# Reordering the scalar, tensor and vector engine work within a tile period of the GNN and MoE kernel (message activations, router and hidden matmuls, hidden_lo)

A Trainium2 kernel in raw Bass, reviewed for correctness before it was run.

## The reference

~~~python
import numpy as np
import jax
import jax.numpy as jnp
def _softmax(x, axis=-1):
    return jax.nn.softmax(x, axis=axis)
def _gelu(x):
    return jax.nn.gelu(x, approximate=True)
def _silu(x):
    return jax.nn.silu(x)
def _sigmoid(x):
    return jax.nn.sigmoid(x)
def _layernorm(x, axis=-1, eps=1e-05):
    m = jnp.mean(x, axis=axis, keepdims=True)
    v = jnp.var(x, axis=axis, keepdims=True)
    return (x - m) / jnp.sqrt(v + eps)
def _scatter_add(tgt, idx, src, axis=0):
    return tgt.at[idx].add(src)
def _segment_sum(src, seg, n):
    return jax.ops.segment_sum(src, seg, n)
kernel_name = 'mk_gnn_ffn_d1_gnn_r32_49109c'
def setup_inputs(seed: int=0):
    np.random.seed(seed)
    _w = jnp.asarray
    def _rec_inputs():
        import jax
        import jax.numpy as jnp
        _gk = jax.random.key(seed)
        x = -8.776e-05 + 1 * jax.random.normal(jax.random.fold_in(_gk, 1), (10000, 512), jnp.float32)
        src = jax.random.randint(jax.random.fold_in(_gk, 2), (10000,), 0, 10000, jnp.int32)
        dst = jnp.minimum((10000 * jax.random.uniform(jax.random.fold_in(_gk, 3), (10000,)) ** 2.0).astype(jnp.int32), 9999)
        _o = jnp.argsort(dst, stable=True)
        src = src[_o]
        dst = dst[_o]
        return (x, src, dst)
    x, src, dst = _rec_inputs()
    def _L0_gnn_setup():
        import jax, jax.numpy as jnp
        import numpy as np
        N_NODES = 10000
        IN_FEAT = 512
        OUT_FEAT = 512
        N_EDGES = 5000
        key = jax.random.key(seed)
        kx, kw, ks, kd = jax.random.split(key, 4)
        x = jax.random.normal(kx, (N_NODES, IN_FEAT), dtype=jnp.float32)
        fan_in, fan_out = (2 * IN_FEAT, OUT_FEAT)
        limit = float(np.sqrt(6.0 / (fan_in + fan_out)))
        w = jax.random.uniform(kw, (OUT_FEAT, 2 * IN_FEAT), dtype=jnp.float32, minval=-limit, maxval=limit)
        src = jax.random.randint(ks, (N_EDGES,), 0, N_NODES, dtype=jnp.int32)
        dst = jax.random.randint(kd, (N_EDGES,), 0, N_NODES, dtype=jnp.int32)
        edge_index = jnp.stack([src, dst], axis=0)
        return {'x': x, 'w': w, 'edge_index': edge_index}
    _L0_gnn_all = _L0_gnn_setup()
    _L0_gnn_in = {k: v for k, v in _L0_gnn_all.items() if k in ('w',)}
    del _L0_gnn_all
    def _L0_ffn_setup():
        import jax, jax.numpy as jnp
        import numpy as np
        B, T, D, F, E, K = (8, 1024, 512, 64, 8, 2)
        def _moe_forward(x, Wr, br, W1, b1, W2, b2):
            Bx, Tx, Dx = x.shape
            xf = x.reshape(-1, Dx)
            logits = xf @ Wr + br
            probs = jax.nn.softmax(logits, axis=-1)
            vals, idx = jax.lax.top_k(probs, K)
            cw = (jax.nn.one_hot(idx, E, dtype=x.dtype) * vals[..., None]).sum(axis=1)
            def body(acc, params):
                W1e, b1e, W2e, b2e, cwe = params
                h = jax.nn.relu(xf @ W1e + b1e)
                y = h @ W2e + b2e
                return (acc + cwe[:, None] * y, None)
            out, _ = jax.lax.scan(body, jnp.zeros_like(xf), (W1, b1, W2, b2, cw.T))
            return out.reshape(Bx, Tx, Dx)
        key = jax.random.key(seed)
        k0, k1, k2, k3 = jax.random.split(key, 4)
        s_d = 1.0 / np.sqrt(D)
        s_f = 1.0 / np.sqrt(F)
        return {'x': jax.random.normal(k0, (B, T, D), jnp.float32), 'Wr': jax.random.uniform(k1, (D, E), jnp.float32, -s_d, s_d), 'br': jnp.zeros((E,), jnp.float32), 'W1': jax.random.uniform(k2, (E, D, F), jnp.float32, -s_d, s_d), 'b1': jnp.zeros((E, F), jnp.float32), 'W2': jax.random.uniform(k3, (E, F, D), jnp.float32, -s_f, s_f), 'b2': jnp.zeros((E, D), jnp.float32)}
    _L0_ffn_all = _L0_ffn_setup()
    _L0_ffn_in = {k: v for k, v in _L0_ffn_all.items() if k in ('Wr', 'br', 'W1', 'b1', 'W2', 'b2')}
    del _L0_ffn_all
    return {'x': x, 'src': src, 'dst': dst, 'L0_gnn_w': _L0_gnn_in['w'], 'L0_ffn_Wr': _L0_ffn_in['Wr'], 'L0_ffn_br': _L0_ffn_in['br'], 'L0_ffn_W1': _L0_ffn_in['W1'], 'L0_ffn_b1': _L0_ffn_in['b1'], 'L0_ffn_W2': _L0_ffn_in['W2'], 'L0_ffn_b2': _L0_ffn_in['b2']}
def reference(x, src, dst, L0_gnn_w, L0_ffn_Wr, L0_ffn_br, L0_ffn_W1, L0_ffn_b1, L0_ffn_W2, L0_ffn_b2):
    import jax
    import jax.numpy as jnp
    def _L0_gnn_ref(x, w, edge_index):
        import jax, jax.numpy as jnp
        import numpy as np
        N_NODES = 10000
        IN_FEAT = 512
        OUT_FEAT = 512
        N_EDGES = 5000
        src, dst = (edge_index[0], edge_index[1])
        msgs = x[src]
        summed = jax.ops.segment_sum(msgs, dst, num_segments=x.shape[0])
        deg = jax.ops.segment_sum(jnp.ones_like(dst, dtype=x.dtype), dst, num_segments=x.shape[0])
        neighbor_mean = summed / jnp.maximum(deg, 1.0)[:, None]
        message = jnp.concatenate([x, neighbor_mean], axis=-1)
        weighted = jnp.einsum('of,nf->no', w, message)
        return jax.nn.relu(weighted)
    def _L0_ffn_ref(x, Wr, br, W1, b1, W2, b2):
        import jax, jax.numpy as jnp
        import numpy as np
        B, T, D, F, E, K = (8, 1024, 512, 64, 8, 2)
        def _moe_forward(x, Wr, br, W1, b1, W2, b2):
            Bx, Tx, Dx = x.shape
            xf = x.reshape(-1, Dx)
            logits = xf @ Wr + br
            probs = jax.nn.softmax(logits, axis=-1)
            vals, idx = jax.lax.top_k(probs, K)
            cw = (jax.nn.one_hot(idx, E, dtype=x.dtype) * vals[..., None]).sum(axis=1)
            def body(acc, params):
                W1e, b1e, W2e, b2e, cwe = params
                h = jax.nn.relu(xf @ W1e + b1e)
                y = h @ W2e + b2e
                return (acc + cwe[:, None] * y, None)
            out, _ = jax.lax.scan(body, jnp.zeros_like(xf), (W1, b1, W2, b2, cw.T))
            return out.reshape(Bx, Tx, Dx)
        return _moe_forward(x, Wr, br, W1, b1, W2, b2)
    edge_index = jnp.stack([src, dst])
    x = x + _L0_gnn_ref(_layernorm(x, axis=-1), L0_gnn_w, edge_index)
    x = x + _L0_ffn_ref(_layernorm(x, axis=-1)[None], L0_ffn_Wr, L0_ffn_br, L0_ffn_W1, L0_ffn_b1, L0_ffn_W2, L0_ffn_b2)[0]
    return x
_drawn_inputs = setup_inputs
def setup_inputs(seed=0):
    import zlib
    import numpy as np
    out = dict(_drawn_inputs(seed))
    spreads = {'L0_ffn_br': (0.0, 0.1), 'L0_ffn_b1': (0.0, 0.764), 'L0_ffn_b2': (0.0, 0.301)}
    factors = {}
    for name, (base, spread) in spreads.items():
        noise = np.random.default_rng([zlib.crc32(name.encode()), seed]).standard_normal(out[name].shape)
        drawn = base * np.exp(spread * noise) if base else spread * noise
        out[name] = jnp.asarray(drawn.astype(out[name].dtype))
    for name, factor in factors.items():
        out[name] = (out[name] * factor).astype(out[name].dtype)
    return out
~~~

## The kernel before

This version passed the check below.

Parts that the change does not touch are left out, as marked.

~~~python
from contextlib import ExitStack
import concourse.bass as bass
from concourse import mybir
from concourse.bass import OrderedEngineSet
F32 = mybir.dt.float32
F32R = mybir.dt.float32r
F16 = mybir.dt.float16
I32 = mybir.dt.int32
ALU = mybir.AluOpType
ACT = mybir.ActivationFunctionType
AX = mybir.AxisListType
P = 128
ITEMS = 2
TRIP = ITEMS * P
UNROLL = 4
EPS = 1e-5
MSG_SCALE = 2048.0
TIE = 1e-38
NORM_STEPS = 2
EDGE_STEPS = 10
NORM2_STEPS = 6
ROUTE_STEPS = 10
def tile_of(k, c):
    return UNROLL * k + c
def uses(k, c, slots):
    return UNROLL // slots * k + c // slots
def moe_gnn_kernel(nc, x, edges, dst, w_gnn, w_router, b_router, w1, b1, w2, b2, out):
    N, D = x.shape
    E = dst.shape[0]
    KC = D // P
    X = b_router.shape[0]
    F = w1.shape[1] // X
    H = X * F
    TILES = -(-N // P)
    TAIL = N - (TILES - 1) * P
    EC = -(-E // P)
    EP = E // EC
    ER = E - EP * EC
    ALL_ITEMS = -(-E // P)
    E_PAD = E + TRIP
    SP_ = 99
    SC = (E - 1) // SP_
    assert SP_ * SC == E - 1 and D == 4 * P and H == D and X == 8
    assert P == 1 << 7
    edge_list = nc.dram_tensor("edge_list", (E_PAD, 2), I32, kind="Internal").ap()
    deg_rows = nc.dram_tensor("deg_rows", (TILES, P + 1), F32, kind="Internal").ap()
    ctx = ExitStack()
    with ctx:
        def sb(name, shape, dt=F32):
            return ctx.enter_context(nc.sbuf_tensor(name, shape, dt))
        def pb(name, dt=F32):
            return ctx.enter_context(nc.psum_tensor(name, [P, 512], dt))
        def sem(name):
            return ctx.enter_context(nc.semaphore(name))
# ... lines 55 to 57 left out
        wg_lo = sb("wg_lo", [P, 2 * KC, D], F32R)
        w1_hi = sb("w1_hi", [P, KC, H], F32R)
        w1_lo = sb("w1_lo", [P, KC, H], F32R)
        w2_hi = sb("w2_hi", [P, KC, D], F32R)
        w2_lo = sb("w2_lo", [P, KC, D], F32R)
# ... lines 63 to 131 left out
        xn2 = sb("xn2", [P, D])
        x2t_hi = sb("x2t_hi", [P, KC, P], F32R)
        x2t_lo = sb("x2t_lo", [P, KC, P], F32R)
        lgt = sb("lgt", [2 * X, P])
        lg = sb("lg", [P, X])
# ... lines 137 to 161 left out
        z_ps = [pb("z0_ps"), pb("z1_ps")]
        h_ps = pb("h_ps")
        y_ps = pb("y_ps")
        t2_ps = pb("t2_ps")
# ... lines 166 to 208 left out
        s_x2t = sem("x2_transposed")
        s_x2hi = sem("x2t_hi_ready")
        s_x2lo = sem("x2t_lo_ready")
        s_lgt = sem("logits_done")
        s_lgc = sem("logits_copied")
        s_lg = sem("logits_transposed")
        s_rt = sem("route_steps")
        s_exp = sem("exp_ready")
        s_gt = sem("gate_transposed")
        s_gtc = sem("gate_rows_ready")
        s_h = sem("hidden_done")
        s_hg = sem("hidden_gated")
        s_ht = sem("hidden_transposed")
# ... lines 222 to 227 left out
        def f32(ap):
            return ap.bitcast(F32)
        def at_least(eng, s, value):
            if not isinstance(value, int) or value > 0:
                eng.wait_ge(s, value)
        def wait_apart(eng, *waits):
            for s, n in waits:
                at_least(eng, s, n)
            eng.sem_inc(s_apart, 1)
        def periods(eng, period):
            first, last = 3, 3 + (TILES - 4 - 3) // UNROLL * UNROLL
            for u in range(-3, first):
                period(0, u)
            with nc.Fori(0, (last - first) // UNROLL, engines=OrderedEngineSet([eng.engine]), hint_back_edge=True) as k:
                for i in range(UNROLL):
                    period(k, first + i)
            for u in range(last, TILES + 1):
                period(0, u)
        def known(k, c):
            looped = not isinstance(k, int)
            return [looped or 0 <= c + i < TILES for i in (-1, 0, 1, 2, 3)]
        def items_to(eng, further, v):
            return 0 if isinstance(v, int) and v == 0 else eng.snap(further) + v
        def buffer_free(n, a, first):
            return n if first else n - 1
        def more_items(eng, v, items, count, second, further, pairs, two_items):
            with eng.If(items > 1):
                second(1 if count == 0 else eng.snap(further) + (v + 1))
                eng.reg_add(further, further, 1)
                with eng.If(items > 2):
                    with eng.Fori(2, items, 2) as j:
                        two_items(j, eng.snap(further) + (v + 1), None if pairs is None else eng.snap(pairs))
                        eng.reg_add(further, further, 2)
                        if pairs is not None:
                            eng.reg_add(pairs, pairs, 1)
        def rows_of(k, c):
            return P if not isinstance(k, int) or c < TILES - 1 else TAIL
        @block.sync
        def _(sync):
# ... lines 267 to 280 left out
            def load_edges(k, c):
                t, slot = tile_of(k, c), c % 2
                at_least(sync, s_raw[slot][1], 16 * uses(k, c, 2))
                start = sync.value_load(plan[0:1, 0, bass.ds(t, 1)], min_val=0, max_val=E)
                sync.dma_start(edge[:, slot, :, :],
# ... lines 286 to 300 left out
            def period(k, c):
                prev, cur, nx1, nx2, nx3 = known(k, c)
                u = tile_of(k, c)
                if nx3:
                    if prev:
                        sync.wait_ge(s_lgt, u)
                    elif nx1:
                        sync.wait_ge(s_mtlo, u + 2)
# ... lines 309 to 319 left out
        def _(pool):
# ... lines 321 to 347 left out
            chunks = [(wg_lo, wg_hi, c, c) for c in range(2 * KC)]
            chunks += [(w1_lo, w1_hi, c, c) for c in range(KC)] + [(w2_lo, w2_hi, c, KC + c) for c in range(KC)]
            for n, (lo, hi, c, at) in enumerate(chunks):
                pool.wait_ge(s_whi, n + 1)
                pool.tensor_tensor(lo[:, c, :], w_stage[:, at, :], f32(hi[:, c, :]), op=ALU.subtract).then_inc(s_wlo, 1)
            def gather(slot, edges_there):
                wait_apart(pool, (s_edge[slot], edges_there))
                for a in range(ITEMS):
                    pool.indirect_dma_start(
                        out=raw[:, slot, a, :], out_offset=None, in_=x[:, :],
                        in_offset=bass.IndirectOffsetOnAxis(ap=edge[:, slot, a, 0:1], axis=0),
                        bounds_check=N - 1, oob_is_err=False).then_inc(s_raw[slot][a], 16)
            further = pool.alloc_register("pool_further")
            pairs = pool.alloc_register("pool_pairs")
            pool.reg_mov(further, 0)
            pool.reg_mov(pairs, 0)
            def message_lo(n, a, first):
                pool.wait_ge(s_msg, n + 1)
                pool.wait_ge(s_mhi, n + 1)
                at_least(pool, s_sum, buffer_free(n, a, first))
                pool.tensor_tensor(msg_lo[:, a, :], msg[:, a, :], msg_hi[:, a, :], op=ALU.subtract).then_inc(s_mlo, 1)
            pool.wait_ge(s_pre, 24)
            def period(k, c):
                prev, cur, nx1, nx2, nx3 = known(k, c)
                if nx3:
                    gather((c + 3) % 2, 16 * (uses(k, c + 3, 2) + 1))
                if nx2:
                    v = tile_of(k, c + 2)
                    items = pool.value_load(plan[0:1, 1, bass.ds(v, 1)], min_val=1, max_val=ALL_ITEMS)
                    message_lo(items_to(pool, further, v), 0, True)
                    def two_items(j, n, turns):
                        start = pool.value_load(plan[0:1, 0, bass.ds(v, 1)], min_val=0, max_val=E)
                        row = pool.snap(nc.s_assert_within(start + j * P, min_val=0, max_val=E,
                                                           skip_runtime_bounds_check_because="a turn starts before the last edge"))
                        wait_apart(pool, (s_sum, n))
                        pool.dma_start(edge[:, 2, :, :],
                                       edge_list[bass.ds(row, TRIP), :].rearrange("(a p) c -> p a c", a=ITEMS)
                                       ).then_inc(s_edge[2], 16)
                        gather(2, (turns + 1) * 16)
                        for a in range(ITEMS):
                            message_lo(n + a, a, False)
                    more_items(pool, v, items, c + 2, lambda n: message_lo(n, 1, False), further, pairs, two_items)
            periods(pool, period)
        @block.scalar
        def _(act):
            act.wait_ge(s_const, 1)
            act.dma_start(dst_all[EP:EP + 1, 0:ER], dst[EP * EC:E].rearrange("(p c) -> p c", p=1)).then_inc(s_dst, 16)
            act.dma_start(wr_stage[:, :, :], w_router.rearrange("(c p) n -> p c n", p=P)).then_inc(s_small, 16)
            act.wait_ge(s_const, 8)
            act.dma_start(br16[0:X, :], b_router.rearrange("(p c) -> p c", c=1)).then_inc(s_small, 16)
            for i in range(3):
                act.dma_start(b2_stage[i * X:(i + 1) * X, :], b2[:, :]).then_inc(s_small, 16)
            for i in range(2):
                act.dma_start(b1_stage[i:i + 1, :], b1.rearrange("(p c) -> p c", p=1)).then_inc(s_small, 16)
            chunks = [(wg_hi, c, c, s_wg[c // KC]) for c in range(2 * KC)]
            chunks += [(w1_hi, c, c, s_w1) for c in range(KC)] + [(w2_hi, c, KC + c, s_w2) for c in range(KC)]
            for hi, c, at, s in chunks:
                act.wait_ge(s, 16)
                act.activation(hi[:, c, :], w_stage[:, at, :], ACT.Copy).then_inc(s_whi, 1)
            further = act.alloc_register("act_further")
            act.reg_mov(further, 0)
            def edge_rows(n, slot, a, first, tile=None):
                lanes = slice(1, 2) if tile is None else slice(0, 2)
                if tile is not None:
                    act.wait_ge(s_norm, NORM_STEPS * (tile[0] + 1))
                act.wait_ge(s_es, n * EDGE_STEPS + 4)
                act.activation(ln_v[:, lanes], mv[:, lanes, 1], ACT.Ln, bias=eps_col[:, 0:1]).then_inc(s_ln, 1)
                act.wait_ge(s_ln, n + 1)
                act.activation(guess[:, lanes], ln_v[:, lanes], ACT.Exp, scale=-0.5).then_inc(s_guess, 1)
                yield
                act.wait_ge(s_es, n * EDGE_STEPS + 10)
                if tile is not None:
                    at_least(act, s_xt, tile[0])
                    act.activation(xn[:, :], x_in[:, tile[1], :], ACT.Identity, bias=shift[:, 0:1],
                                   scale=scale[:, 0:1]).then_inc(s_xn, 1)
                yield
                at_least(act, s_mlo, buffer_free(n, a, first))
                act.activation(msg[:, a, :], raw[:, slot, a, :], ACT.Identity, bias=shift[:, 1:2],
                               scale=scale[:, 1:2]).then_inc(s_msg, 1)
                at_least(act, s_sum, buffer_free(n, a, first))
                act.activation(msg_hi[:, a, :], raw[:, slot, a, :], ACT.Identity, bias=shift[:, 1:2],
                               scale=scale[:, 1:2]).then_inc(s_mhi, 1)
                yield
            def item(n, slot, a):
                for _ in edge_rows(n, slot, a, False):
                    pass
            def two_items(j, n, turns):
                for a in range(ITEMS):
                    item(n + a, 2, a)
            def period(k, c):
                prev, cur, nx1, nx2, nx3 = known(k, c)
                u = tile_of(k, c)
                if nx2:
                    v = u + 2
                    items = act.value_load(plan[0:1, 1, bass.ds(v, 1)], min_val=1, max_val=ALL_ITEMS)
                if nx2:
                    rows = edge_rows(items_to(act, further, v), c % 2, 0, True, (v, (c + 2) % 4))
                    next(rows)
                    next(rows)
                if prev:
                    act.wait_ge(s_ht, u)
                    at_least(act, s_y, u - 1)
                    act.activation(ht_hi[:, :, :], t13_ps[:, :].rearrange("p (c n) -> p c n", c=KC), ACT.Copy).then_inc(s_hthi, 1)
                    act.wait_ge(s_gt, u)
                    act.activation(gt_rows[:, :], r_ps[0:3 * X, 256:256 + P], ACT.Copy).then_inc(s_gtc, 1)
                if cur:
                    act.wait_ge(s_n2, NORM2_STEPS * u + 2)
                    act.activation(ln_v2[:, :], mv2[:, 1:2], ACT.Ln, bias=eps_col[:, 0:1]).then_inc(s_ln2, 1)
                    act.wait_ge(s_ln2, u + 1)
                    act.activation(guess2[:, :], ln_v2[:, :], ACT.Exp, scale=-0.5).then_inc(s_guess2, 1)
                if nx2:
                    next(rows)
                if cur:
                    act.wait_ge(s_n2, NORM2_STEPS * u + 6)
                    at_least(act, s_x2t, u)
                    act.activation(xn2[:, :], x1[:, c % 2, :], ACT.Identity, bias=shift2[:, 0:1],
                                   scale=rstd2[:, 0:1]).then_inc(s_xn2, 1)
                if nx2:
                    more_items(act, v, items, c + 2, lambda n: item(n, c % 2, 1), further, None, two_items)
                if cur:
                    act.wait_ge(s_x2t, u + 1)
                    at_least(act, s_h, u)
                    act.activation(x2t_hi[:, :, :], t2_ps[:, :].rearrange("p (c n) -> p c n", c=KC), ACT.Copy).then_inc(s_x2hi, 1)
                if nx2:
                    act.wait_ge(s_xt, v + 1)
                    act.activation(xt_hi[:, :, :], t13_ps[:, :].rearrange("p (c n) -> p c n", c=KC), ACT.Copy).then_inc(s_xthi, 1)
                if cur:
                    act.wait_ge(s_lgt, u + 1)
                    act.activation(lgt[:, :], r_ps[0:2 * X, 0:P], ACT.Identity, bias=br16[:, 0:1]).then_inc(s_lgc, 1)
                if nx2:
                    act.wait_ge(s_sum, act.snap(further) + (v + 1))
                    at_least(act, s_z, u + 1)
                    act.activation(mt_hi[:, c % 2, :, :], m_ps[:, :].rearrange("p (c n) -> p c n", c=KC), ACT.Copy,
                                   scale=1.0 / MSG_SCALE).then_inc(s_mthi, 1)
                if cur:
                    act.wait_ge(s_rt, ROUTE_STEPS * u + 2)
                    act.activation(ex[:, :], lg[:, :], ACT.Exp, bias=neg_max[:, 0:1],
                                   accum_out=ex_sum[:, 0:1]).then_inc(s_exp, 1)
            act.wait_ge(s_small, 16 * 7)
            act.preload_act_table_set("natural_log_exp_and_others")
            act.wait_ge(s_pre, 24)
            periods(act, period)
        @block.tensor
        def _(pe):
            pe.wait_ge(s_pre, 7)
            for c in range(EC):
                last = nc.tensor.matmul(r_ps[0:TILES, 0:P], in_tile[:, c, :], in_node[:, c, :],
                                        start=(c == 0), stop=(c == EC - 1))
            last.then_inc(s_hist, 1)
            pe.wait_ge(s_const, 11)
            pe.wait_ge(s_pre, 12)
            nc.tensor.matmul(m_ps[0:1, 0:2 * TILES], count[:, :], before[:, :], start=True, stop=True).then_inc(s_span, 1)
            nc.tensor.matmul(m_ps[0:1, 256:257], fall[:, :], ones[0:SP_, 0:1], start=True, stop=True).then_inc(s_span, 1)
            further = pe.alloc_register("pe_further")
            pe.reg_mov(further, 0)
            def product(bank, hi, lo, w_hi, w_lo, w_from, start, stop):
                for c in range(KC):
                    nc.tensor.matmul(bank[:, :], hi[:, c, :], w_hi[:, w_from + c, :], start=start and c == 0, stop=False)
                    nc.tensor.matmul(bank[:, :], hi[:, c, :], w_lo[:, w_from + c, :], start=False, stop=False)
                    last = nc.tensor.matmul(bank[:, :], lo[:, c, :], w_hi[:, w_from + c, :], start=False,
                                            stop=stop and c == KC - 1)
                return last
            def sum_item(n, a, first):
                pe.wait_ge(s_mlo, n + 1)
                for c in range(KC):
                    for part in (msg_hi, msg_lo):
                        last = nc.tensor.matmul(m_ps[:, c * P:(c + 1) * P], part[:, a, c * P:(c + 1) * P],
                                                onehot[:, a, :], start=first and c == 0 and part is msg_hi,
                                                stop=False, skip_group_check=True)
                last.then_inc(s_sum, 1)
            def two_items(j, n, turns):
                for a in range(ITEMS):
                    sum_item(n + a, a, False)
            def transpose_rows(bank, rows):
                for c in range(KC):
                    last = nc.tensor.transpose(bank[:, c * P:(c + 1) * P], rows[:, c * P:(c + 1) * P], ident[:, :])
                return last
            def period(k, c):
                prev, cur, nx1, nx2, nx3 = known(k, c)
                u = tile_of(k, c)
                v = u + 2
                if nx2:
                    items = pe.value_load(plan[0:1, 1, bass.ds(v, 1)], min_val=1, max_val=ALL_ITEMS)
                if cur:
                    if isinstance(k, int) and c == 0:
                        pe.wait_ge(s_wlo, 2 * KC)
                    pe.wait_ge(s_mtlo, u + 1)
                    product(z_ps[c % 2], mt_hi[:, c % 2, :, :], mt_lo[:, c % 2, :, :], wg_hi, wg_lo, KC, False, True).then_inc(s_z, 1)
                if prev:
                    pe.wait_ge(s_hg, u)
                    transpose_rows(t13_ps, hid[:, :, :].rearrange("p x f -> p (x f)")).then_inc(s_ht, 1)
                    pe.wait_ge(s_rt, ROUTE_STEPS * u)
                    nc.tensor.transpose(r_ps[0:3 * X, 256:256 + P], gate_parts[:, :, :].rearrange("p a x -> p (a x)"),
                                        ident[:, :]).then_inc(s_gt, 1)
                if nx1:
                    if isinstance(k, int) and c == -1:
                        pe.wait_ge(s_wlo, KC)
                    pe.wait_ge(s_xtlo, u + 2)
                    at_least(pe, s_x1, u)
                    product(z_ps[(c + 1) % 2], xt_hi, xt_lo, wg_hi, wg_lo, 0, True, False).then_inc(s_zx, 1)
                if prev:
                    if isinstance(k, int) and c == 1:
                        pe.wait_ge(s_wlo, 4 * KC)
                    pe.wait_ge(s_htlo, u)
                    at_least(pe, s_out, u - 1)
                    pe.wait_ge(s_gtc, u)
                    nc.tensor.matmul(y_ps[:, :], gt_rows[:, :], b2_rows[:, :], start=True, stop=False)
                    product(y_ps, ht_hi, ht_lo, w2_hi, w2_lo, 0, False, True).then_inc(s_y, 1)
                if cur:
                    pe.wait_ge(s_xn2, u + 1)
                    at_least(pe, s_x2lo, u)
                    transpose_rows(t2_ps, xn2[:, :]).then_inc(s_x2t, 1)
                if nx2:
                    pe.wait_ge(s_xn, v + 1)
                    at_least(pe, s_htlo, u)
                    at_least(pe, s_xtlo, v)
                    transpose_rows(t13_ps, xn[:, :]).then_inc(s_xt, 1)
                    at_least(pe, s_mtlo, v)
                    sum_item(items_to(pe, further, v), 0, True)
                    more_items(pe, v, items, c + 2, lambda n: sum_item(n, 1, False), further, None, two_items)
                if cur:
                    if isinstance(k, int) and c == 0:
                        pe.wait_ge(s_wlo, 3 * KC)
                        pe.wait_ge(s_pre, 35)
                    at_least(pe, s_gtc, u)
                    for part, ready in ((x2t_hi, s_x2hi), (x2t_lo, s_x2lo)):
                        pe.wait_ge(ready, u + 1)
                        for c_ in range(KC):
                            last = nc.tensor.matmul(r_ps[0:2 * X, 0:P], wr[:, c_, :], part[:, c_, :],
                                                    start=(part is x2t_hi and c_ == 0), stop=(part is x2t_lo and c_ == KC - 1))
                    last.then_inc(s_lgt, 1)
                    at_least(pe, s_hg, u)
                    nc.tensor.matmul(h_ps[:, :], ones2[:, :], b1_rows[:, :], start=True, stop=False)
                    for c_ in range(KC):
                        if c_ == KC - 1:
                            pe.wait_ge(s_lgc, u + 1)
                        nc.tensor.matmul(h_ps[:, :], x2t_hi[:, c_, :], w1_hi[:, c_, :], start=False, stop=False)
                    nc.tensor.transpose(r_ps[:, 128:128 + 2 * X], lgt[:, :], ident[0:2 * X, 0:2 * X]).then_inc(s_lg, 1)
                    for c_ in range(KC):
                        nc.tensor.matmul(h_ps[:, :], x2t_hi[:, c_, :], w1_lo[:, c_, :], start=False, stop=False)
                        last = nc.tensor.matmul(h_ps[:, :], x2t_lo[:, c_, :], w1_hi[:, c_, :], start=False, stop=(c_ == KC - 1))
                    last.then_inc(s_h, 1)
            pe.wait_ge(s_pre, 24)
            periods(pe, period)
        @block.vector
        def _(dve):
            def upto(n):
                dve.wait_ge(s_pre, n)
            dve.wait_ge(s_const, 17)
            dve.wait_ge(s_dst, 32)
            dve.tensor_scalar(hi_i[:, :], dst_all[:, :], 7, None, op0=ALU.arith_shift_right).then_inc(s_pre, 1)
            dve.tensor_scalar(lo_i[:, :], dst_all[:, :], P - 1, None, op0=ALU.bitwise_and).then_inc(s_pre, 1)
            dve.tensor_copy(iota16[:, :], iota_i[:, :]).then_inc(s_pre, 1)
            upto(1)
            dve.tensor_copy(dst_tile[:, :], hi_i[:, :]).then_inc(s_pre, 1)
            upto(2)
            dve.tensor_copy(dst_node[:, :], lo_i[:, :]).then_inc(s_pre, 1)
            upto(5)
            dve.tensor_tensor(in_tile[:, :, :], dst_tile[:, :].unsqueeze(2).broadcast_to((P, EC, TILES)),
                              iota16[:, 0:TILES].unsqueeze(1).broadcast_to((P, EC, TILES)), op=ALU.is_equal).then_inc(s_pre, 1)
            dve.tensor_tensor(in_node[:, :, :], dst_node[:, :].unsqueeze(2).broadcast_to((P, EC, P)),
                              iota16[:, :].unsqueeze(1).broadcast_to((P, EC, P)), op=ALU.is_equal).then_inc(s_pre, 1)
            dve.tensor_copy(iota[:, :], iota_i[:, :]).then_inc(s_pre, 1)
            dve.tensor_copy(deg_tab[:, P:P + 1], base_i[:, :]).then_inc(s_pre, 1)
            dve.wait_ge(s_pairs, 32)
            dve.tensor_tensor(falls[:, :], dst_a[:, :], dst_b[:, :], op=ALU.is_gt).then_inc(s_pre, 1)
            upto(10)
            dve.tensor_reduce(fall[:, :], falls[:, :], axis=AX.X, op=ALU.add).then_inc(s_pre, 1)
            dve.wait_ge(s_hist, 1)
            dve.tensor_reduce(count[:, :], r_ps[0:TILES, 0:P], axis=AX.X, op=ALU.add).then_inc(s_pre, 1)
            dve.tensor_scalar(degree[:, :], r_ps[0:TILES, 0:P], 1.0, None, op0=ALU.max).then_inc(s_pre, 1)
            upto(13)
            dve.reciprocal(deg_tab[:, 0:P], degree[:, :]).then_inc(s_pre, 1)
            dve.wait_ge(s_span, 2)
            dve.tensor_copy(span[:, :, :], m_ps[0:1, 0:2 * TILES].rearrange("p (a t) -> p a t", a=2)).then_inc(s_pre, 1)
            dve.tensor_scalar(unsorted[:, :], m_ps[0:1, 256:257], 1.0, None, op0=ALU.min).then_inc(s_pre, 1)
            upto(16)
            dve.tensor_scalar(is_sorted[:, :], unsorted[:, :], -1.0, 1.0, op0=ALU.mult, op1=ALU.add).then_inc(s_pre, 1)
            dve.tensor_scalar(items_i[:, :], span[:, 1, :], float(P - 1), None, op0=ALU.add).then_inc(s_pre, 1)
            upto(18)
            dve.tensor_scalar(items_s[:, :], items_i[:, :], 7, None, op0=ALU.arith_shift_right).then_inc(s_pre, 1)
            upto(19)
            dve.tensor_scalar(items_f[:, :], items_s[:, :], 1.0, None, op0=ALU.max).then_inc(s_pre, 1)
            upto(20)
            dve.tensor_scalar(more[:, :], items_f[:, :], -1.0, float(ALL_ITEMS), op0=ALU.mult, op1=ALU.add).then_inc(s_pre, 1)
            upto(21)
# ... lines 634 to 664 left out
            def edge_part(n, slot, rd, a, first, lanes, settle):
# ... lines 666 to 668 left out
                step(1)
                at_least(dve, s_sum, buffer_free(n, a, first))
                dve.tensor_scalar(onehot[:, a, :], iota[:, :], rel[:, 0:1], None, op0=ALU.is_equal).then_inc(s_es, 1)
                wait_apart(dve, (s_es, base + 2))
# ... lines 673 to 686 left out
                step(8)
                at_least(dve, s_mhi, n)
                dve.scalar_tensor_tensor(scale[:, lanes], rstd[:, lanes], MSG_SCALE, weight[:, lanes],
                                         op0=ALU.mult, op1=ALU.mult).then_inc(s_es, 1)
# ... lines 691 to 693 left out
            def period(k, c):
                prev, cur, nx1, nx2, nx3 = known(k, c)
                u = tile_of(k, c)
                v = u + 2
                def norm2(n):
                    if not cur:
                        return
                    base = NORM2_STEPS * u
                    if n == 0:
# ... lines 703 to 706 left out
                        dve.wait_ge(s_x1, u + 1)
                        dve.bn_stats(stat2[:, :], x1[:, c % 2, :]).then_inc(s_n2, 1)
                    elif n == 2:
                        wait_apart(dve, (s_n2, base + 1))
                        dve.bn_aggr(mv2[:, :], stat2[:, :]).then_inc(s_n2, 1)
                    elif n == 3:
                        dve.wait_ge(s_n2, base + 2)
                        dve.wait_ge(s_guess2, u + 1)
                        dve.scalar_tensor_tensor(newton2[:, :], guess2[:, :], -0.5, guess2[:, :],
                                                 op0=ALU.mult, op1=ALU.mult).then_inc(s_n2, 1)
                    elif n == 4:
                        dve.wait_ge(s_n2, base + 3)
                        dve.scalar_tensor_tensor(newton2[:, :], mv2[:, 1:2], EPS, newton2[:, :],
                                                 op0=ALU.add, op1=ALU.mult).then_inc(s_n2, 1)
                    elif n == 5:
                        dve.wait_ge(s_n2, base + 4)
                        at_least(dve, s_xn2, u)
                        dve.scalar_tensor_tensor(rstd2[:, :], newton2[:, :], 1.5, guess2[:, :],
                                                 op0=ALU.add, op1=ALU.mult).then_inc(s_n2, 1)
                    elif n == 6:
                        dve.wait_ge(s_n2, base + 5)
                        dve.scalar_tensor_tensor(shift2[:, :], mv2[:, 0:1], -1.0, rstd2[:, :],
                                                 op0=ALU.mult, op1=ALU.mult).then_inc(s_n2, 1)
                def hidden_lo():
                    if prev:
                        dve.wait_ge(s_hthi, u)
                        at_least(dve, s_y, u - 1)
                        dve.tensor_tensor(ht_lo[:, :, :], t13_ps[:, :].rearrange("p (c n) -> p c n", c=KC),
                                          f32(ht_hi[:, :, :]), op=ALU.subtract).then_inc(s_htlo, 1)
                if prev:
                    dve.wait_ge(s_h, u)
                    at_least(dve, s_ht, u - 1)
                    dve.scalar_tensor_tensor(hid[:, :, :], h_ps[:, :].rearrange("p (x f) -> p x f", x=X), 0.0,
                                             gate[:, :].unsqueeze(2).broadcast_to((P, X, F)),
                                             op0=ALU.max, op1=ALU.mult).then_inc(s_hg, 1)
                if nx2:
                    items = dve.value_load(plan[0:1, 1, bass.ds(v, 1)], min_val=1, max_val=ALL_ITEMS)
                    n = items_to(dve, further, v)
                    def settle():
                        dve.wait_ge(s_norm, NORM_STEPS * v + 2)
                    wait_apart(dve, (s_norm, NORM_STEPS * v + 1))
                    dve.bn_aggr(mv[:, 0, :], stat[:, :]).then_inc(s_norm, 1)
                    edge_part(n, c % 2, c % 2, 0, True, slice(0, 2), settle)
                for i in range(3):
                    norm2(i)
                hidden_lo()
                for i in range(3, 7):
                    norm2(i)
                if nx2:
                    def item(n, slot, a, loads):
                        edge_stats(n, slot, c % 2, a, loads)
                        edge_part(n, slot, c % 2, a, False, slice(1, 2), lambda: None)
                    def two_items(j, n, turns):
                        for a in range(ITEMS):
                            item(n + a, 2, a, (turns + 1) * 16)
                    more_items(dve, v, items, c + 2, lambda n: item(n, c % 2, 1, 16 * (uses(k, c + 2, 2) + 1)),
                               further, pairs, two_items)
                if nx3:
                    w = v + 1
                    n = items_to(dve, further, w)
                    dve.wait_ge(s_rdeg[(c + 3) % 2], 16 * (uses(k, c + 3, 2) + 1))
                    edge_stats(n, (c + 3) % 2, (c + 3) % 2, 0, 16 * (uses(k, c + 3, 2) + 1))
                    dve.wait_ge(s_x[(c + 3) % 4], 16 * (uses(k, c + 3, 4) + 1))
                    dve.bn_stats(stat[:, :], x_in[:, (c + 3) % 4, :]).then_inc(s_norm, 1)
                if prev:
                    dve.wait_ge(s_y, u)
                    at_least(dve, s_st[(c - 1) % 2], 16 * uses(k, c - 1, 2))
                    dve.tensor_tensor(o_sb[:, (c - 1) % 2, :], y_ps[:, :], x1[:, (c - 1) % 2, :],
                                      op=ALU.add).then_inc(s_out, 1)
                if cur:
                    dve.wait_ge(s_x2hi, u + 1)
                    at_least(dve, s_h, u)
                    dve.tensor_tensor(x2t_lo[:, :, :], t2_ps[:, :].rearrange("p (c n) -> p c n", c=KC),
                                      f32(x2t_hi[:, :, :]), op=ALU.subtract).then_inc(s_x2lo, 1)
                if nx2:
                    dve.wait_ge(s_xthi, v + 1)
                    dve.tensor_tensor(xt_lo[:, :, :], t13_ps[:, :].rearrange("p (c n) -> p c n", c=KC),
                                      f32(xt_hi[:, :, :]), op=ALU.subtract).then_inc(s_xtlo, 1)
                if cur:
                    def routed(n):
                        dve.wait_ge(s_rt, ROUTE_STEPS * u + n)
                    dve.wait_ge(s_lg, u + 1)
                    at_least(dve, s_gt, u)
                    dve.tensor_reduce(lg[:, :], r_ps[:, 128:128 + 2 * X].rearrange("p (a x) -> p x a", a=2),
                                      axis=AX.X, op=ALU.add).then_inc(s_rt, 1)
                    routed(1)
                    dve.tensor_reduce(neg_max[:, :], lg[:, :], axis=AX.X, op=ALU.max, negate=True).then_inc(s_rt, 1)
                    dve.tensor_tensor(lg_diff[:, :, :], lg[:, :].unsqueeze(1).broadcast_to((P, X, X)),
                                      lg[:, :].unsqueeze(2).broadcast_to((P, X, X)), op=ALU.subtract).then_inc(s_rt, 1)
                    routed(3)
                    dve.tensor_tensor(beats[:, :, :], lg_diff[:, :, :], tie_bar[:, :, :], op=ALU.is_ge).then_inc(s_rt, 1)
                    routed(4)
                    dve.tensor_reduce(rank[:, :], beats[:, :, :], axis=AX.X, op=ALU.add).then_inc(s_rt, 1)
                if nx2:
                    dve.wait_ge(s_mthi, v + 1)
                    at_least(dve, s_z, u + 1)
                    dve.scalar_tensor_tensor(mt_lo[:, c % 2, :, :], m_ps[:, :].rearrange("p (c n) -> p c n", c=KC),
                                             1.0 / MSG_SCALE, f32(mt_hi[:, c % 2, :, :]), op0=ALU.mult,
# ... lines 805 to 816 left out
            periods(dve, period)
    return nc
_OUT = ((10000, 512), "float32")
def kernel(x, src, dst, L0_gnn_w, L0_ffn_Wr, L0_ffn_br, L0_ffn_W1, L0_ffn_b1, L0_ffn_W2, L0_ffn_b2):
# ... lines 821 to 825 left out
    X, D, F = w1.shape
# ... lines 827 to 837 left out
    }
    nc = bacc.Bacc("TRN2", target_bir_lowering=False, num_devices=1)
    feed, args = {}, []
    for name, a in arrays.items():
        a = np.ascontiguousarray(a)
        feed[f"in_{name}"] = a
        args.append(nc.dram_tensor(f"in_{name}", a.shape, mybir.dt.from_np(a.dtype), kind="ExternalInput").ap())
    shape, dtype = _OUT
    args.append(nc.dram_tensor("out_0", shape, mybir.dt.from_np(np.dtype(dtype)), kind="ExternalOutput").ap())
    moe_gnn_kernel(nc, *args)
    r = run_bass_kernel_spmd(nc, [feed], core_ids=[0])
    return r.results[0]["out_0"]
~~~

## The change

The change shortens the waits inside one tile period. ScalarE evacuates the transposed hidden rows before it forms `xn` and `msg`, and `msg_hi` becomes a step of its own. TensorE starts the router and hidden matmuls on `x2t_hi` as soon as that half is ready, and fills the wait for `x2t_lo` and for the copied logits with other hidden matmuls. VectorE computes `hidden_lo` right after the first `norm2` step, so the second expert product can start sooner.

~~~diff
--- before.py
+++ after.py
@@ -423,8 +423,9 @@
                 yield
                 at_least(act, s_mlo, buffer_free(n, a, first))
                 act.activation(msg[:, a, :], raw[:, slot, a, :], ACT.Identity, bias=shift[:, 1:2],
                                scale=scale[:, 1:2]).then_inc(s_msg, 1)
+                yield
                 at_least(act, s_sum, buffer_free(n, a, first))
                 act.activation(msg_hi[:, a, :], raw[:, slot, a, :], ACT.Identity, bias=shift[:, 1:2],
                                scale=scale[:, 1:2]).then_inc(s_mhi, 1)
                 yield
@@ -442,15 +443,17 @@
                     items = act.value_load(plan[0:1, 1, bass.ds(v, 1)], min_val=1, max_val=ALL_ITEMS)
                 if nx2:
                     rows = edge_rows(items_to(act, further, v), c % 2, 0, True, (v, (c + 2) % 4))
                     next(rows)
-                    next(rows)
                 if prev:
                     act.wait_ge(s_ht, u)
                     at_least(act, s_y, u - 1)
                     act.activation(ht_hi[:, :, :], t13_ps[:, :].rearrange("p (c n) -> p c n", c=KC), ACT.Copy).then_inc(s_hthi, 1)
                     act.wait_ge(s_gt, u)
                     act.activation(gt_rows[:, :], r_ps[0:3 * X, 256:256 + P], ACT.Copy).then_inc(s_gtc, 1)
+                if nx2:
+                    next(rows)
+                    next(rows)
                 if cur:
                     act.wait_ge(s_n2, NORM2_STEPS * u + 2)
                     act.activation(ln_v2[:, :], mv2[:, 1:2], ACT.Ln, bias=eps_col[:, 0:1]).then_inc(s_ln2, 1)
                     act.wait_ge(s_ln2, u + 1)
@@ -568,27 +571,31 @@
                 if cur:
                     if isinstance(k, int) and c == 0:
                         pe.wait_ge(s_wlo, 3 * KC)
                         pe.wait_ge(s_pre, 35)
-                    at_least(pe, s_gtc, u)
-                    for part, ready in ((x2t_hi, s_x2hi), (x2t_lo, s_x2lo)):
-                        pe.wait_ge(ready, u + 1)
+                    def route(part, start):
                         for c_ in range(KC):
                             last = nc.tensor.matmul(r_ps[0:2 * X, 0:P], wr[:, c_, :], part[:, c_, :],
-                                                    start=(part is x2t_hi and c_ == 0), stop=(part is x2t_lo and c_ == KC - 1))
-                    last.then_inc(s_lgt, 1)
+                                                    start=start and c_ == 0, stop=not start and c_ == KC - 1)
+                        return last
+                    def hidden(part, weights, c_from, c_to):
+                        for c_ in range(c_from, c_to):
+                            last = nc.tensor.matmul(h_ps[:, :], part[:, c_, :], weights[:, c_, :], start=False,
+                                                    stop=part is x2t_lo and c_ == KC - 1)
+                        return last
+                    pe.wait_ge(s_x2hi, u + 1)
+                    at_least(pe, s_gtc, u)
+                    route(x2t_hi, True)
                     at_least(pe, s_hg, u)
                     nc.tensor.matmul(h_ps[:, :], ones2[:, :], b1_rows[:, :], start=True, stop=False)
-                    for c_ in range(KC):
-                        if c_ == KC - 1:
-                            pe.wait_ge(s_lgc, u + 1)
-                        nc.tensor.matmul(h_ps[:, :], x2t_hi[:, c_, :], w1_hi[:, c_, :], start=False, stop=False)
+                    hidden(x2t_hi, w1_hi, 0, 2)
+                    pe.wait_ge(s_x2lo, u + 1)
+                    route(x2t_lo, False).then_inc(s_lgt, 1)
+                    hidden(x2t_hi, w1_hi, 2, KC)
+                    pe.wait_ge(s_lgc, u + 1)
                     nc.tensor.transpose(r_ps[:, 128:128 + 2 * X], lgt[:, :], ident[0:2 * X, 0:2 * X]).then_inc(s_lg, 1)
-                    for c_ in range(KC):
-                        nc.tensor.matmul(h_ps[:, :], x2t_hi[:, c_, :], w1_lo[:, c_, :], start=False, stop=False)
-                        last = nc.tensor.matmul(h_ps[:, :], x2t_lo[:, c_, :], w1_hi[:, c_, :], start=False, stop=(c_ == KC - 1))
-                    last.then_inc(s_h, 1)
-            pe.wait_ge(s_pre, 24)
+                    hidden(x2t_hi, w1_lo, 0, KC)
+                    hidden(x2t_lo, w1_hi, 0, KC).then_inc(s_h, 1)
             periods(pe, period)
         @block.vector
         def _(dve):
             def upto(n):
@@ -746,12 +753,11 @@
                         dve.wait_ge(s_norm, NORM_STEPS * v + 2)
                     wait_apart(dve, (s_norm, NORM_STEPS * v + 1))
                     dve.bn_aggr(mv[:, 0, :], stat[:, :]).then_inc(s_norm, 1)
                     edge_part(n, c % 2, c % 2, 0, True, slice(0, 2), settle)
-                for i in range(3):
-                    norm2(i)
+                norm2(0)
                 hidden_lo()
-                for i in range(3, 7):
+                for i in range(1, 7):
                     norm2(i)
                 if nx2:
                     def item(n, slot, a, loads):
                         edge_stats(n, slot, c % 2, a, loads)
~~~

## The check

The check is the build for the chip, then a run in the instruction-level simulator with its race detector on. The run must end, and the outputs must be finite and agree with the reference within bounds. The ways it can end:

A. it passes
B. a data race: two accesses to the same memory (SBUF, PSUM or DRAM) that nothing orders, a PSUM bank conflict among them
C. a semaphore race: a wait that different increments can meet, or an increment or clear that is not ordered with a wait and can change what the wait sees
D. deadlock or hang: instructions wait on each other for ever, whether the build finds the cycle, the simulator stops, or the run times out
E. NaN or inf turns up in an output or on the way
F. wrong values: finite, but they differ from the reference by more than the check allows
G. a read of memory that was never written or still holds another tile's data, or an access out of bounds
H. the build refuses the kernel: no space, an operand or instruction that the hardware rules do not allow, or a check of the builder such as low-precision accumulation
I. the chip stops the program with an error

## The review, before the run

**Least trusted: TensorE's entry into the periods.** The diff also removes `pe.wait_ge(s_pre, 24)` in front of `periods(pe, period)`.

- Pool and ScalarE keep that wait, because each period reads `plan`.
- TensorE reads it too: `items = pe.value_load(plan[0:1, 1, bass.ds(v, 1)], ...)`.
- TensorE's remaining waits before the loop are `s_pre` 7, `s_const` 11 and `s_pre` 12. It then issues the two `s_span` matmuls.
- Period -3 has only `nx3`, so TensorE does nothing in it. Period -2 has `nx2`, and its first TensorE instruction is the load of `plan[0, 1, 0]`.

Counting VectorE's increments:
- `count` is 12, `degree` 13 and the reciprocal 14.
- VectorE then does `dve.wait_ge(s_span, 2)`, which needs TensorE's own matmuls to finish.
- `span` is 15, `unsorted` 16, `is_sorted` 17, `items_i` 18, `items_s` 19, `items_f` 20 and `more` 21.
- The item counts in `plan` need `items_f`, so `plan` is written after 20, in the elided lines behind `upto(21)`.

TensorE therefore loads `plan` right after issuing the matmuls that VectorE must still wait for. `s_span` orders the matmuls before the `plan` write, but not the later load. The Trainium skill's architecture page says engines run their own instruction streams and synchronise only through semaphores, so nothing orders this read and write.

The later `pe.wait_ge(s_pre, 35)` sits in `cur` with c == 0, two periods too late. The `s_mlo` wait in `sum_item` also comes after the load. The load of `plan[0, 1, 0]` is always too early.

The value matters. With dst = 10000·U², tile 0 receives about 10000·√0.0128 ≈ 1131 edges, about 9 items. Garbage gives TensorE another trip count than the other engines. The race detector should report the unordered read and write of `plan`. A bounds check in `value_load` could fire earlier on the unwritten word.

**Rest of the change, checked:**

- Generator steps: `edge_rows` now yields after `guess`, `xn`, `msg` and `msg_hi`. The period calls `next` once, then twice, then once, so all four run in every `nx2` period. `item` drains the generator.
- `msg_hi` still waits on `s_sum` and `msg` on `s_mlo`. Pool's `message_lo` waits on both `s_msg` and `s_mhi`. `xn` still precedes `msg_hi`, so `at_least(dve, s_mhi, n)` still protects `scale`.
- `r_ps`: the router group stays open across `h_ps` matmuls, which are in another bank. No other `r_ps` write falls between `route(x2t_hi, True)` and `route(x2t_lo, False)`. Only the first matmul has start and only the last has stop. `s_gtc` still guards the earlier gate rows.
- `s_lgt` comes after both router halves. The logits transpose waits on `s_lgc`, after ScalarE's read.
- `h_ps`: `s_hg` is waited for before the bias start. The slices 0–2 and 2–KC plus two full passes give the same 12 products as before. The final stop and `s_h` are on the last one.
- `x2t_hi` and `x2t_lo`: `s_x2hi` and `s_x2lo` precede first use, and their rewrites wait on `s_h`.
- `hidden_lo` needs `s_hthi`. ScalarE reaches it after the first `rows` step, which needs only work issued earlier on VectorE. `norm2(0)` consumes the z product, which TensorE issues first in the period. No cycle found.
- `m_ps` reuse after `span`: `sum_item` waits on `s_mlo`, and Pool keeps its `s_pre` 24 wait, so that path stays ordered.
- Numerics: only the summation order changes, in fp32.

Chances: A 4%, B 57%, C 2%, D 6%, E 2%, F 3%, G 21%, H 1%, I 4%.

Forecast: B

## The result

The version read memory that it had not written, or went out of bounds.

~~~text
RuntimeError: Attempt to read data for sbuf tensor plan (id: 58) accessed memory that's uninitialized
~~~

## The repair

A later version passed the same check. Against the failing version:

~~~diff
--- before.py
+++ after.py
@@ -586,21 +586,23 @@
                     at_least(pe, s_gtc, u)
                     route(x2t_hi, True)
                     at_least(pe, s_hg, u)
                     nc.tensor.matmul(h_ps[:, :], ones2[:, :], b1_rows[:, :], start=True, stop=False)
                     hidden(x2t_hi, w1_hi, 0, 2)
                     pe.wait_ge(s_x2lo, u + 1)
                     route(x2t_lo, False).then_inc(s_lgt, 1)
                     hidden(x2t_hi, w1_hi, 2, KC)
                     pe.wait_ge(s_lgc, u + 1)
+                    hidden(x2t_hi, w1_lo, 0, 1)
                     nc.tensor.transpose(r_ps[:, 128:128 + 2 * X], lgt[:, :], ident[0:2 * X, 0:2 * X]).then_inc(s_lg, 1)
-                    hidden(x2t_hi, w1_lo, 0, KC)
+                    hidden(x2t_hi, w1_lo, 1, KC)
                     hidden(x2t_lo, w1_hi, 0, KC).then_inc(s_h, 1)
+            pe.wait_ge(s_pre, 24)
             periods(pe, period)
         @block.vector
         def _(dve):
             def upto(n):
                 dve.wait_ge(s_pre, n)
             dve.wait_ge(s_const, 17)
             dve.wait_ge(s_dst, 32)
             dve.tensor_scalar(hi_i[:, :], dst_all[:, :], 7, None, op0=ALU.arith_shift_right).then_inc(s_pre, 1)
             dve.tensor_scalar(lo_i[:, :], dst_all[:, :], P - 1, None, op0=ALU.bitwise_and).then_inc(s_pre, 1)
~~~

## Why

**The lines.** The change deletes one line at the end of TensorE's block:

`pe.wait_ge(s_pre, 24)`

It stood directly before `periods(pe, period)`. Pool and ScalarE keep the same line before their periods. TensorE needs it because its period starts with `items = pe.value_load(plan[0:1, 1, bass.ds(v, 1)], min_val=1, max_val=ALL_ITEMS)` whenever `nx2` holds.

**First load.** `periods` calls `period(0, -3)` first. There `known` makes only the entry for c + 3 = 0 true, so `nx3` alone holds and TensorE does nothing. In `period(0, -2)`, c + 2 = 0 makes `nx2` true, u is -2 and v is 0. TensorE's first instruction of that period is the load of `plan[0, 1, 0]`.

**What still holds TensorE back.** The waits left ahead of that load are `s_pre` 7, `s_const` 11 and `s_pre` 12. After them come the two matmuls that raise `s_span`, then a register move.

**What the plan needs.** VectorE's printed increments of `s_pre` run as follows:

- `count` makes 12, `degree` 13 and the reciprocal 14.
- `dve.wait_ge(s_span, 2)` then holds VectorE until both of TensorE's matmuls have finished.
- `span` makes 15, `unsorted` 16, `is_sorted` 17, `items_i` 18, `items_s` 19, `items_f` 20 and `more` 21.

The item counts therefore still have to pass through a chain of dependent VectorE operations that starts only after `s_span` reaches 2. TensorE goes on to its load straight after issuing those matmuls and waits for nothing in between. The load reads `plan` before anything has written it, and the simulator stops with "Attempt to read data for sbuf tensor plan (id: 58) accessed memory that's uninitialized".

**What does not help.** The waits on `s_mlo` in `sum_item` and on `s_xn` come after the load in the same period. `pe.wait_ge(s_pre, 35)` comes in the `cur` branch at c == 0, two periods later.

**The repair.** It puts `pe.wait_ge(s_pre, 24)` back before `periods(pe, period)`. This is a cure, because it orders TensorE's first read behind the same count that Pool and ScalarE wait for. The rest of the repair splits `hidden(x2t_hi, w1_lo, 0, KC)` into `0, 1` before the logits transpose and `1, KC` after it. That issues the same hidden products in the same order, the first of them now ahead of the transpose, and has nothing to do with `plan`.

**What is not settled.** The message names the tensor but not the engine. TensorE is identified because the version before passed, the only wait removed ahead of any printed read of `plan` is TensorE's, and the repair restores exactly that one. The write of `plan` itself is in lines not printed. That it completes by count 24 is inferred from the wait in Pool, ScalarE and the passing versions. The restored wait and the matmul split were run only together.

## On a chip

The fault could do harm on a chip: the architecture page of the Trainium skill says that engines run their own streams and synchronise only through semaphores, so TensorE could load whatever bytes SBUF held there as its item count. By the code, a count that differs from the other engines' could leave TensorE waiting on `s_mlo` for items that never come, summing a later tile's messages into this one, or summing too few items. None of these outcomes was run.

## The review in hindsight

The review named the cause: the removed `pe.wait_ge(s_pre, 24)`, the load of `plan[0, 1, 0]` in period -2, and the s_pre count that puts the plan after 20. It chose another letter, B, and gave G 21%.

The step that went wrong is "The race detector should report the unordered read and write of `plan`." It assumed that the read would go through and be paired with the later write. Its own counting said otherwise: the load is "always too early", so at that moment the word had no writer yet. The simulator tracks memory that was never written, so the read itself is the first thing to stop the run. The next sentence came close, with "could fire earlier on the unwritten word", but it expected a bounds check on the value instead of a refusal of the read.

The checks of the remaining change agree with the repaired version, which keeps those lines apart from the split of the `w1_lo` products and passes.

## What to carry to other kernels

When a block of engine code is reordered, list the waits that stood between the setup and the loop, and check that each engine reading a setup result still has its own, or waits before the read on something raised after another engine's. A wait in another engine's stream does not by itself protect this one, and a wait below the read in the same stream comes too late for it. When an ordering is missing, ask whether the read comes before the tensor's first write: if it does, then for most reads of an SBUF tensor, such as this load of `plan`, expect the simulator to refuse it as uninitialised before a race is reported.
